# A change to a kernel

A Trainium2 kernel in raw Bass. Each change is traced through the code before it is run; then its result is given, and at the end why.

## The inputs

From the reference program:

~~~python
kernel_name = 'mk_prb_d2_jaxref_r8_63f836'
~~~

The reference program's inputs, by name, type and shape:

~~~text
L0_attn_x: float32 [1, 2048, 128]
L0_attn_W_kqv: float32 [384, 128]
L0_attn_W_proj: float32 [128, 128]
L0_attn_q_norm_w: float32 [8]
L0_attn_k_norm_w: float32 [8]
L0_ffn_routers: float32 [4, 128, 16]
L0_ffn_W1: float32 [16, 128, 512]
L0_ffn_W2: float32 [16, 512, 128]
L1_attn_w_attn: float32 [128, 144]
L1_attn_w_proj: float32 [128, 128]
L1_ffn_n1_w: float32 [128]
L1_ffn_n2_w: float32 [128]
L1_ffn_wq: float32 [128, 128]
L1_ffn_wk: float32 [128, 128]
L1_ffn_wv: float32 [128, 128]
L1_ffn_wo: float32 [128, 128]
L1_ffn_qn_w: float32 [8]
L1_ffn_kn_w: float32 [8]
L1_ffn_gate_w: float32 [4, 128]
L1_ffn_e0_up: float32 [256, 128]
L1_ffn_e0_down: float32 [128, 256]
L1_ffn_e1_w1: float32 [256, 128]
L1_ffn_e1_w2: float32 [256, 128]
L1_ffn_e1_down: float32 [128, 256]
L1_ffn_e2_l1: float32 [256, 128]
L1_ffn_e2_l2: float32 [256, 256]
L1_ffn_e2_l3: float32 [256, 256]
L1_ffn_e2_l4: float32 [128, 256]
L1_ffn_e3_down: float32 [128, 128]
L1_ffn_e3_up: float32 [256, 128]
L1_ffn_e3_out: float32 [128, 256]
~~~

## The kernel

This version passes the check below. Parts that the changes do not touch are left out, as marked.

~~~python
from contextlib import ExitStack
import numpy as np
import concourse.bass as bass
from concourse import mybir
F32 = mybir.dt.float32
BF16 = mybir.dt.bfloat16
I32 = mybir.dt.int32
ALU = mybir.AluOpType
ACT = mybir.ActivationFunctionType
AX = mybir.AxisListType
P = 128
T = 2048
NT = T // P
C = 128
H = 16
D = C // H
HG = 4
GL = H // HG
NCH = T // 512
E0, FF, LAYERS = 16, 512, 4
KF = FF // P
NS = (T - E0) // P + E0
Mz = 32
E1, HID = 4, 256
OPR = 64
MROW = 6 * D
MASKED = -1.0e30
STEPS = [(c, j) for c in range(NCH) for j in range(4 * c + 4)]
COMBOS = [tk for c in range(NCH) for tk in [(4 * c + i, kc) for i in range(4) for kc in range(c)]
          + [(4 * c + 3 - i, c) for i in range(4)]]
NSTEP = len(STEPS)
CHUNK_END = [STEPS.index((c, 4 * c + 3)) for c in range(NCH)]
CHUNK_START = [0] + [e + 1 for e in CHUNK_END[:-1]]
TURN_AT = {0: (1, "K"), 1: (1, "Q"), 7: (2, "K"), 8: (2, "Q"), 17: (3, "K"), 18: (3, "Q")}
TURN_NEXT_AT = {33: (0, "K"), 34: (0, "Q")}
MAX_AT = {CHUNK_END[c] + 1: c for c in range(NCH - 1)}
MAX_LAST_AT, OUT_LAST_AT = 1, 2
OUT_AT = {CHUNK_END[c] + 2: c for c in range(NCH - 1)}
WINDOWS = {(1, "gather"): (0, 8), (2, "scatter"): (8, 16), (2, "gather"): (16, 24),
           (3, "scatter"): (24, 32), (3, "gather"): (32, NSTEP)}
UNIT_AT = {**{2 + n: ("hT1", n) for n in range(4)}, **{8 + n: ("qkv1", n) for n in range(NT)}}
PROJECT_AT = {**{3 + n: ("yTa", n) for n in range(4)}, **{9 + n: ("proja", n) for n in range(4)}}
NORM_AT = 14
NORM_TILES = (1, 4, 6, 10, 13)
PACK_TILES = (16, 20, 24)
CONSTS = dict(ident=128, mask_kq=128, mask_qk=128, before=128, ones=128, cos=NT * D, sin=NT * D,
              upto=E0 * E0, iota=E0, tiles=NS)
def const_at():
    at, out = 0, {}
    for name, n in CONSTS.items():
        out[name] = (at, at + n)
        at += n
    return out, at
def need(eng, sem, value):
    if isinstance(value, int) and value <= 0:
        return
    eng.wait_ge(sem, value)
class Steps:
    def __init__(self, eng, sem, passed=None):
        self.eng, self.sem, self.n, self.loop, self.passed = eng, sem, 0, 0, passed
    def __call__(self, ins):
        ins.then_inc(self.sem, 1)
        self.n += 1
    def sync(self):
        need(self.eng, self.sem, self.n + self.loop)
        if self.passed is not None and not isinstance(self.loop, int):
            self.eng.sem_inc(self.passed, 1)
def build(nc, a, out):
    cat, ncon = const_at()
    with ExitStack() as ctx:
        def sb(name, shape, dt=F32):
            return ctx.enter_context(nc.sbuf_tensor(name, shape, dt))
        def ps(name, shape):
            return ctx.enter_context(nc.psum_tensor(name, shape, F32))
        def sem(name):
            return ctx.enter_context(nc.semaphore(name))
        consts = sb("consts", [P, ncon])
        con = {k: consts[:, lo:hi] for k, (lo, hi) in cat.items()}
        ident = con["ident"]
        cos = con["cos"].rearrange("p (t d) -> p t d", d=D)
# ... lines 81 to 103 left out
        GW = 3 * NT * HG * D
        big = sb("big", [P, 25600 + 2 * GL * GW])
        kqv = big[:, 25600:25600 + 2 * GL * GW].rearrange("p (g i t c) -> p g i t c", g=2 * GL, i=3, t=NT)
        EXPERTS_AT = 12288
        w1 = big[:, EXPERTS_AT:EXPERTS_AT + E0 * FF]
        w2 = big[:, EXPERTS_AT + E0 * FF:EXPERTS_AT + 2 * E0 * FF]
        TABLES_AT = EXPERTS_AT + 2 * E0 * FF
        at = [0]
        def part(nwords):
            lo = at[0]
            at[0] += nwords
            return big[:, lo:at[0]]
        qtok = part(NT * HG * OPR // 2).bitcast(BF16).rearrange("p (t h r) -> p t h r", h=HG, r=OPR)
        ktok = part(NT * HG * OPR // 2).bitcast(BF16).rearrange("p (t h r) -> p t h r", h=HG, r=OPR)
        moe_w = big[:, 0:27 * P]
        def q_operand():
            return part(T).bitcast(BF16).rearrange("p (a t) -> p a t", a=2)
        def k_operand():
            return part(2 * T).bitcast(BF16).rearrange("p (h t) -> p h t", h=HG)
        qT, kT = [q_operand()], [k_operand()]
        halves = (big[:, at[0] - 2 * T:at[0] - T], big[:, at[0] - T:at[0]])
        ya_T = halves[0]
        kst = [part(512).bitcast(BF16).rearrange("p (a t) -> p a t", a=2) for _ in range(2)]
        rest = part(NT * HG * D).rearrange("p (t h d) -> p t h d", h=HG, d=D)
        mT = [part(256).bitcast(BF16) for _ in range(2)]
        assert at[0] <= EXPERTS_AT
        qT.append(q_operand())
        kT.append(k_operand())
        vpad = [part(NT * HG * 32).rearrange("p (t h d) -> p t h d", h=HG, d=32) for _ in range(2)]
        mqa_rows = big[:, at[0]:at[0] + NT * (C + 2 * D)].rearrange("p (t c) -> p t c", t=NT)
        probs = [[w.rearrange("p (a t) -> p a t", a=2) for w in (part(1024), xT[:, 1024 * i:1024 * i + 1024])]
                 for i in range(2)]
        oT = [part(512) for _ in range(2)]
        assert at[0] <= 25600
        hidden = [big[:, 27 * P + 1024 * i:27 * P + 1024 * i + 1024].rearrange("p (k t) -> p k t", k=2)
                  for i in range(2 * 6)]
        mask_row = sb("mask_row", [P, 512], BF16)
        masked = sb("masked", [P, 2, 512], BF16)
        mpart = sb("mpart", [P, 2, 4, HG, NCH])
        negm = sb("negm", [P, 2, 4, HG])
        mtok = sb("mtok", [P, 2, 4, HG, 2], BF16)
        rec = sb("rec", [P, 2, 4, HG])
        rt = big[:, TABLES_AT + C:TABLES_AT + C + 6 * NT * E0].rearrange("p (i n) -> p i n", i=6)
        ohb = sb("ohb", [P, NT, E0], BF16)
        wtop = sb("wtop", [P, NT])
        small = sb("small", [P, 4, NT])
        slot = sb("slot", [P, NT], I32)
        cnt_i = sb("cnt_i", [P, 2, E0], I32)
        ntile = sb("ntile", [P, 3, E0])
        owner_f = sb("owner_f", [P, NS])
        owner = sb("owner", [P, NS], I32)
        xs = scratch[:, 0:8 * C].rearrange("p (b c) -> p b c", c=C)
        w1s = scratch[:, 8 * C:16 * C].rearrange("p (b c) -> p b c", c=FF)
        hT = scratch[:, 16 * C:28 * C].rearrange("p (b c) -> p b c", c=FF)
        TILES_AT = TABLES_AT + C + 6 * NT * E0
        yo = big[:, TILES_AT:TILES_AT + 8 * C].rearrange("p (b c) -> p b c", c=C)
        xsT = big[:, TILES_AT + 8 * C:TILES_AT + 10 * C].rearrange("p (b c) -> p b c", c=P)
        assert TILES_AT + 10 * C <= 25600 + GL * GW
        zeros = big[:, TABLES_AT:TABLES_AT + C]
        xs_dram = nc.dram_tensor("xs_dram", [NS * P, C], F32, kind="Internal").ap()
        ys_dram = nc.dram_tensor("ys_dram", [NS * P, C], F32, kind="Internal").ap()
        st = [ps("st0", [P, 2, 512]), ps("st1", [P, 2, 512])]
        oacc = ps("oacc", [P, 512])
        sq = [ps("sq0", [P, 512]), ps("sq1", [P, 512])]
        misc = ps("misc", [P, 512])
        banks = [st[0][:, 0, :], st[0][:, 1, :], st[1][:, 0, :], st[1][:, 1, :]]
        consts_in = sem("consts_in")
        x_in = sem("x_in")
        w_in, routers_in, w_kqv_in = sem("w_in"), sem("routers_in"), sem("w_kqv_in")
        experts_in = sem("experts_in")
        moe_in = sem("moe_in")
        out_done = sem("out_done")
        dve_step = sem("dve_step")
        pool_step, pool_passed = sem("pool_step"), sem("pool_passed")
        consts_cast = sem("consts_cast")
        slots_zeroed = sem("slots_zeroed")
        var_ready, sd_ready = sem("var_ready"), sem("sd_ready")
        cur_ready = sem("cur_ready")
        DENSE = {"xT0": 4, "kqv0": NT, "yT0": 4, "proj0": 4, "xT1": 4, "mqa": NT, "hT1": 4, "qkv1": NT,
                 "yTa": 4, "proja": 4, "yTb": 4, "projb": 4, "xfT": 4, "gate": 1}
        done = {k: sem(f"{k}_done") for k in DENSE}
        freed = {k: sem(f"{k}_read") for k in DENSE}
        norm_sq, norm_sd, norm_recip = sem("norm_sq"), sem("norm_sd"), sem("norm_recip")
        kqv_ready = sem("kqv_ready")
        xn_ready = sem("xn_ready")
        mqa_spread = sem("mqa_spread")
        curT_done, curT_read = sem("curT_done"), sem("curT_read")
        logits_done, exp_ready = sem("logits_done"), sem("exp_ready")
        dif_ready, onehot_ready, rank_done = sem("dif_ready"), sem("onehot_ready"), sem("rank_done")
        slot_ready, owner_ready = sem("slot_ready"), sem("owner_ready")
        scattered, gathered = sem("scattered"), [sem(f"gathered{q}") for q in range(4)]
        count_done = sem("count_done")
        xs_loaded = [sem(f"xs_loaded{i}") for i in range(2)]
        ys_stored = [sem(f"ys_stored{i}") for i in range(2)]
        xsT_done, xsT_read = sem("xsT_done"), sem("xsT_read")
        w1_picked, up_done, silu_done = sem("w1_picked"), sem("up_done"), sem("silu_done")
        down_done, down_read = sem("down_done"), sem("down_read")
        pads_zeroed = sem("pads_zeroed")
        vpad_set = sem("vpad_set")
        qk_packed, v_packed = sem("qk_packed"), sem("v_packed")
        turned, turn_read = sem("turned"), sem("turn_read")
        k_loaded = [sem(f"k_loaded{c}") for c in range(NCH)]
        m_loaded = [sem(f"m_loaded{c}") for c in range(NCH)]
        sq_done, max_done = sem("sq_done"), sem("max_done")
        negm_ready, mT_done, mT_read = sem("negm_ready"), sem("mT_done"), sem("mT_read")
        st_done, exp_done, pv_done = sem("st_done"), sem("exp_done"), sem("pv_done")
        o_read, oT_done, y_done = sem("o_read"), sem("oT_done"), sem("y_done")
        wts_ready, gate_exp, gate_dif = sem("wts_ready"), sem("gate_exp"), sem("gate_dif")
        moe_done, moe_read = sem("moe_done"), sem("moe_read")
        mix_done, mix_read, gated = sem("mix_done"), sem("mix_read"), sem("gated")
        block = ctx.enter_context(nc.Block())
        def tok(tile):
            return slice(tile * P, tile * P + P)
        def group(i, slot_):
            if isinstance(slot_, int):
                return kqv[:, slot_, i, :, :].rearrange("p t (h d) -> p t h d", d=D)
            return kqv[:, bass.ds(slot_, 1), i, :, :].rearrange("p a t (h d) -> p (a t) h d", d=D)
        def mqa_part(i, g):
            if i == 1:
                return kqv[:, g, 1, :, :], mqa_rows[:, :, HG * D * g:HG * D * g + HG * D]
            lo = C if i == 0 else C + D
            return group(i, g), mqa_rows[:, :, lo:lo + D].unsqueeze(2).to_broadcast([P, NT, HG, D])
        def bodies(eng, emit, first, last, slot0, steps=None, per_pair=0, peel=1):
            g = first
            while g < first + peel:
                emit(eng, g - 1 if g > first else None, g, g + 1, g + 2, g % 2, slot0)
                g += 1
            pairs = (last - 1 - g) // 2
# ... lines 232 to 242 left out
            while g <= last:
                emit(eng, g - 1, g, g + 1 if g < last else None, g + 2 if g + 1 < last else None, g % 2, slot0)
                g += 1
            emit(eng, last, None, None, None, 0, slot0)
        L0 = (0, GL - 1, -GL)
        L1 = (GL, 3 * GL - 1, GL)
        PEEL1 = 3
        def sp_attention(sp, gp, ga, gb, gt, par, slot0, part_=None):
            if gb is None and ga is None:
                return
            pb = None if gb is None else nxt(ga, par, gb)
            for s in range(*(part_ or (0, NSTEP))):
                if ga is None and s == 0:
                    keys_to(sp, gb, pb, 0)
                if gb is not None:
                    if s in TURN_AT and TURN_AT[s][1] == "K":
                        keys_to(sp, gb, pb, TURN_AT[s][0])
                    if s in MAX_AT:
                        max_to(sp, gb, pb, MAX_AT[s])
                if ga is not None and s == MAX_LAST_AT:
                    max_to(sp, ga, par, NCH - 1)
                if gt is not None and s in TURN_NEXT_AT and TURN_NEXT_AT[s][1] == "K":
                    keys_to(sp, gt, 1 - pb, 0)
        def nxt(ga, par, gb):
            return gb % 2 if ga is None else 1 - par
        def fill(emit, eng, l, move):
            if (l, move) in WINDOWS:
                emit(eng, None, None, 0, None, 0, -GL, WINDOWS[l, move])
        def fill_quarter(emit, eng, l, q):
            if (l, "gather") in WINDOWS:
                lo, hi = WINDOWS[l, "gather"]
                at_ = [lo + (hi - lo) * i // 4 for i in range(5)]
                emit(eng, None, None, 0, None, 0, -GL, (at_[q], at_[q + 1]))
        def keys_to(sp, g, par, c):
            sp.wait_ge(turn_read, 8 * g + 2 * c + 1)
            cols = slice(512 * c, 512 * c + 512)
            for b in range(2):
                rows = slice(64 * b, 64 * b + 64)
                sp.dma_start(kT[par][rows, b:HG:2, cols], kst[c % 2][rows, :, :]).then_inc(k_loaded[c], 16)
        def max_to(sp, g, par, c):
            sp.wait_ge(mT_read, 4 * g + c + 1)
            for h in range(HG):
                row = 64 * (h % 2) + MROW
                sp.dma_start(qT[par][row:row + 2, h // 2, 512 * c:512 * c + 512],
                             mT[c % 2][2 * h:2 * h + 2, :]).then_inc(m_loaded[c], 16)
        QUAD = 4
        NQ = -(-NS // QUAD)
        xs_tiles = xs_dram.rearrange("(s p) c -> p s c", p=P)
        ys_tiles = ys_dram.rearrange("(s p) c -> p s c", p=P)
        def quad_size(q):
            return min(QUAD, NS - QUAD * q)
        def moves(l, q):
            return len(range(q % 2, NQ, 2)) * l + q // 2 + 1
        @block.sync
        def _(sp):
            sp.dma_start(x[:, :, :], a["x"]).then_inc(x_in, 16)
            sp.dma_start(consts[:, :], a["consts"]).then_inc(consts_in, 16)
            sp.dma_start(routers[:, :], a["routers"]).then_inc(routers_in, 16)
            sp.dma_start(w_kqv[:, :], a["w_kqv"]).then_inc(w_kqv_in, 16)
# ... lines 302 to 337 left out
        def pack(eng, steps, g, slot_, which):
            for i in range(3):
                pack_part(eng, steps, slot_, which, i)
        def pack_part(eng, steps, slot_, which, i):
            src = group(1 if which == "Q" else 0, slot_)
            dst = qtok if which == "Q" else ktok
            places = ((0, 1, 3), (2, 4), (5,)) if which == "Q" else ((0, 2, 5), (1, 4), (3,))
            cols = places[i]
            left = src if i == 0 else rest
            for col in cols:
                steps(eng.tensor_copy(dst[:, :, :, D * col:D * col + D], left))
            if i < 2:
                steps.sync()
                steps(eng.tensor_tensor(rest, left, dst[:, :, :, D * cols[0]:D * cols[0] + D], ALU.subtract))
                steps.sync()
        def pool_qk(pool, steps, g, slot_):
            need(pool, turned, 8 * g)
            steps.sync()
            pack(pool, steps, g, slot_, "K")
            steps.sync()
            pack(pool, steps, g, slot_, "Q")
            steps.sync()
            pool.nop().then_inc(qk_packed, 1)
        def pool_v(pool, steps, g, par, slot_):
            if not isinstance(g, int) or g >= 2:
                pool.wait_ge(pv_done, NSTEP * (g - 1))
                pool.sem_inc(pool_passed, 1)
            pool.tensor_copy(vpad[par][:, :, :, 0:D], group(2, slot_)).then_inc(v_packed, 1)
        PACK_STEPS = 2 * 8
        @block.gpsimd
        def _(pool):
# ... lines 369 to 373 left out
            def zero_pad(par):
                for b in range(2):
                    steps.sync()
                    steps(pool.memset(kT[par][64 * (1 - b):64 * (1 - b) + 64, b:HG:2, :], 0.0))
                steps.sync()
# ... lines 379 to 403 left out
            pool_v(pool, steps, 0, 0, GL)
            def emit(eng, gp, ga, gb, gt, par, slot0):
                if gb is not None:
                    pool_v(eng, steps, gb, nxt(ga, par, gb), gb - slot0)
                if slot0 == GL and isinstance(ga, int) and ga in (GL, GL + 1):
                    heads_norm(ga - GL)
                if gt is not None:
                    pool_qk(eng, steps, gt, gt - slot0)
# ... lines 412 to 449 left out
        other_attention = {}
        prev = []
        def take_misc(pe, next_reader):
            for s_, v in prev:
                need(pe, s_, v)
            prev[:] = [next_reader]
        def attn_pe(pe, gp, ga, gb, gt, par, slot0, part_=None):
            pb = nxt(ga, par, gb) if gb is not None else None
            def turn(g, c, kind):
                n = 8 * g + 2 * c + (kind == "Q")
                take_misc(pe, (turn_read, n + 1))
                need(pe, qk_packed, g + 1)
                view = misc[:, :].bitcast(BF16).rearrange("p (a t) -> p a t", a=2)
                src = ktok if kind == "K" else qtok
                for a_ in range(2):
                    for t in range(4):
                        m = pe.transpose(view[:, a_, tok(t)],
                                         src[:, 4 * c + t, 2 * a_:2 * a_ + 2, :].rearrange("p h r -> p (h r)"),
                                         identb)
                m.then_inc(turned, 1)
            def turn_max(g, c):
                take_misc(pe, (mT_read, 4 * g + c + 1))
                pe.wait_ge(negm_ready, 4 * g + c + 1)
                view = misc[0:2 * HG, :].bitcast(BF16)
                for t in range(4):
                    m = pe.transpose(view[:, tok(t)], mtok[:, c % 2, t, :, :].rearrange("p h e -> p (h e)"),
                                     identb)
                m.then_inc(mT_done, 1)
            def turn_out(g, c):
                take_misc(pe, (y_done, 4 * g + c + 1))
                pe.wait_ge(o_read, 4 * g + c + 1)
                for t in range(4):
                    m = pe.transpose(misc[:, tok(t)], oT[c % 2][:, tok(t)], ident)
                m.then_inc(oT_done, 1)
            def scores_t(g, gpar, s, a_):
                c, j = STEPS[s]
                off = 128 * max(0, j - 4 * c)
                if j == 0:
                    pe.wait_ge(m_loaded[c], 64 * (g + 1))
                need(pe, exp_done, 2 * NSTEP * g + (2 * (s - 1) + a_ + 1))
                for b in range(2):
                    o = st[a_][:, b, :]
                    m = pe.matmul(o[:, off:512], kT[gpar][:, 2 * a_ + b, tok(j)],
                                  qT[gpar][:, a_, 512 * c + off:512 * c + 512], start=True, stop=j < 4 * c)
                    if j >= 4 * c:
                        m = pe.matmul(o[:, off:off + 128], identb, mask_kq, start=False, stop=True)
                m.then_inc(st_done, 1)
            def scores(g, gpar, s, h):
                t, kc = COMBOS[s]
                c = t // 4
                if s in CHUNK_START and h == 0:
                    pe.wait_ge(turn_read, 8 * g + 2 * c + 2)
                    pe.wait_ge(k_loaded[c], 32 * (g + 1))
                n = min(512, (t + 1) * P - 512 * kc)
                need(pe, max_done, HG * NSTEP * g + (HG * s + h - 1))
                o = sq[h % 2]
                pe.matmul(o[:, 0:n], qT[gpar][:, h // 2, tok(t)], kT[gpar][:, h, 512 * kc:512 * kc + n],
                          start=True, stop=True).then_inc(sq_done, 1)
            def weigh(g, gpar, s):
                c, j = STEPS[s]
                off = 128 * max(0, j - 4 * c)
                pe.wait_ge(exp_done, 2 * NSTEP * g + (2 * s + 2))
                if s == 0:
                    pe.wait_ge(vpad_set, 3)
                    pe.wait_ge(v_packed, g + 1)
                if j == 0:
                    need(pe, o_read, 4 * g + c)
                for h in range(HG):
                    m = pe.matmul(oacc[32 * h:32 * h + 32, off:512], vpad[gpar][:, j, h, :],
                                  probs[s % 2][h // 2][:, h % 2, off:512], start=(j == 0), stop=(j == 4 * c + 3),
                                  tile_position=(0, 32 * h))
                m.then_inc(pv_done, 1)
            if ga is None and gb is None:
                prev[:] = [(y_done, 4 * gp + 3)]
                turn_out(gp, NCH - 1)
                return
            if ga is not None and gb is None:
                prev[:] = [(y_done, 4 * gp + 3)]
            elif ga is not None:
                prev[:] = [(turn_read, 8 * gb + 2)]
            lo, hi = part_ or (0, NSTEP)
            if ga is None and lo == 0:
                turn(gb, 0, "K")
                turn(gb, 0, "Q")
            for s in range(lo, hi):
                units = iter(range(HG))
                if gb is not None:
                    scores(gb, pb, s, next(units))
                for a_ in range(2):
                    if ga is not None and s + 1 < NSTEP:
                        scores_t(ga, par, s + 1, a_)
                    elif ga is not None and gb is not None:
                        scores_t(gb, pb, 0, a_)
                    if gb is not None:
                        scores(gb, pb, s, next(units))
                if ga is not None:
                    weigh(ga, par, s)
                if gb is not None:
                    scores(gb, pb, s, next(units))
                if gb is not None and s in TURN_AT:
                    turn(gb, *TURN_AT[s])
                if gb is not None and s in MAX_AT:
                    turn_max(gb, MAX_AT[s])
                if ga is not None and s == MAX_LAST_AT:
                    turn_max(ga, NCH - 1)
                if ga is not None and s in OUT_AT:
                    turn_out(ga, OUT_AT[s])
                if gp is not None and s == OUT_LAST_AT:
                    turn_out(gp, NCH - 1)
                if gt is not None and s in TURN_NEXT_AT:
                    turn(gt, *TURN_NEXT_AT[s])
                if ga is None and gb == GL and s in UNIT_AT:
                    name, n = UNIT_AT[s]
                    if name == "hT1" and n == 0:
                        pe.wait_ge(xn_ready, 2)
                    if name == "qkv1" and n == 0:
# ... lines 566 to 569 left out
                if ga == 3 * GL - 1 and s in PROJECT_AT:
                    name, n = PROJECT_AT[s]
                    if name == "yTa" and n == 0:
                        pe.wait_ge(max_done, HG * NSTEP * 3 * GL)
                    if name == "proja" and n == 0:
                        pe.wait_ge(freed["yTa"], 4)
                    need(pe, freed[name], n - 1)
                    project[name](n, sq[n % 2]).then_inc(done[name], 1)
            if ga is None and part_ == (NSTEP, NSTEP):
                turn(gt, 0, "K")
                turn(gt, 0, "Q")
            if ga is None and lo in (NSTEP, 0) and hi == NSTEP:
                if gb == GL:
                    pe.wait_ge(freed["qkv1"], NT)
                for a_ in range(2):
                    scores_t(gb, pb, 0, a_)
        def dense(pe, name, emit, before=None, units=None):
            if before is not None:
                pe.wait_ge(freed[before], DENSE[before])
            for n in units or range(DENSE[name]):
                if n >= 4:
                    pe.wait_ge(freed[name], n - 3)
                emit(n, banks[n % 4]).then_inc(done[name], 1)
        def turn_tiles(pe, src):
            def emit(n, bank):
                for t in range(4):
                    m = pe.transpose(bank[:, tok(t)], src(4 * n + t), ident)
                return m
            return emit
        def times(pe, w, cols):
            def emit(n, bank):
                return pe.matmul(bank[:, 0:cols], xT[:, tok(n)], w, start=True, stop=True)
            return emit
        def times4(pe, w, src=xT):
            def emit(n, bank):
                for t in range(4):
                    m = pe.matmul(bank[:, tok(t)], src[:, tok(4 * n + t)], w, start=True, stop=True)
                return m
            return emit
        UP0, DN0, W1_, W2_, DN1 = 0, 2, 4, 6, 8
        L1_, L2_, L3_, L4_, DN3, UP3, OUT3 = 10, 12, 16, 20, 22, 23, 25
        MOE = [(W1_, 2, 1, None, 1, "silu"), (W2_, 2, 1, None, 1, "times"),
               (UP0, 2, 1, None, 0, "gelu"), (L1_, 2, 1, None, 2, "gelu"), (DN3, 1, 1, None, 4, "gelu"),
               (L2_, 2, 2, 2, 3, "gelu"), (UP3, 2, 1, 4, 5, "gelu"), (L3_, 2, 2, 3, 2, "gelu")]
        MOE_UNITS = [(b + k_out * 1, k_out, ki, src, dst, f) for b, ko, ki, src, dst, f in MOE for k_out in range(ko)]
        NU = len(MOE_UNITS)
        LAST_AT = [NU * (2 * i + 1) // 8 for i in range(4)]
        LASTS = [(DN0, 0), (DN1, 1), (L4_, 2), (OUT3, 5)]
        def block_w(b):
            return moe_w[:, P * b:P * b + P]
        def unit_ready(src, u):
            _, _, _, s, d, _ = MOE_UNITS[u]
            ns = [v for v in range(u) if MOE_UNITS[v][4] == s and s is not None]
            return max(ns) + 1 if ns else 0
        def moe_pe(pe):
            pe.wait_ge(moe_in, 16)
            mbanks = banks
            def unit(c, u):
                b, ko, ki, src, dst, f = MOE_UNITS[u]
                if (c, u) == (0, 4):
# ... lines 630 to 633 left out
                n = NU * c + u
                need(pe, moe_read, n - 3)
                need(pe, moe_read, NU * c + unit_ready(src, u) if src is not None else 0)
                for k in range(ki):
                    rhs = xT[:, 512 * c:512 * c + 512] if src is None else hidden[6 * (c % 2) + src][:, k, :]
                    blk = b + (k * 2 if ki == 2 else 0)
                    m = pe.matmul(banks[n % 4], block_w(blk), rhs, start=(k == 0), stop=(k == ki - 1))
                m.then_inc(moe_done, 1)
            def last(c, t):
                n = 4 * c + t
                need(pe, mix_read, n - 1)
                o = sq[n % 2]
                for e, (b, src) in enumerate(LASTS):
                    for k in range(2):
                        m = pe.matmul(o[:, P * e + Mz:P * e + C], hidden[6 * (c % 2) + src][:, k, tok(t)],
                                      block_w(b + k)[:, Mz:C], start=(k == 0), stop=(k == 1))
                m.then_inc(mix_done, 1)
            for c in range(NCH + 1):
                for u in range(NU):
                    if c < NCH:
                        unit(c, u)
                    if c > 0 and u in LAST_AT:
                        if u == LAST_AT[0]:
                            pe.wait_ge(moe_read, NU * c)
                        last(c - 1, LAST_AT.index(u))
        @block.tensor
        def _(pe):
            pe.wait_ge(consts_in, 16)
            pe.wait_ge(cur_ready, NT)
            dense(pe, "xT0", turn_tiles(pe, lambda t: xn[:, t, :]))
            pe.wait_ge(freed["xT0"], 4)
            pe.wait_ge(routers_in, 16)
            def turn_rows(l, n):
                pe.wait_ge(cur_ready, NT * (l + 1) - 4 * (3 - n))
                for t in range(4):
                    m = pe.transpose(banks[n][:, tok(t)], xn[:, 4 * n + t, :], ident)
                m.then_inc(curT_done, 1)
            def logits(l, n):
                if l > 0:
                    pe.wait_ge(curT_read, 4 * (l - 1) + n + 1)
                for t in range(4 * n, 4 * n + 4):
                    m = pe.matmul(oacc[:, E0 * t:E0 * t + E0], xT[:, tok(t)], routers[:, l * E0:l * E0 + E0],
                                  start=True, stop=True)
                if n == 3:
                    m.then_inc(logits_done, 1)
# ... lines 679 to 749 left out
            bodies(pe, attn_pe, *L0)
            pe.wait_ge(y_done, 4 * GL)
            dense(pe, "yT0", turn_tiles(pe, lambda t: y[:, t, GL:2 * GL, :].rearrange("p g c -> p (g c)")))
            pe.wait_ge(freed["yT0"], 4)
# ... lines 754 to 766 left out
            def turn_chunk(n, bank):
                pe.wait_ge(y_done, 4 * (3 * GL - 1) + n + 1)
                return other_y(n, bank)
            dense(pe, "yTb", turn_chunk)
            def project_chunk(n, bank):
                pe.wait_ge(freed["yTb"], n + 1)
                return times4(pe, w_o[:, :])(n, bank)
            dense(pe, "projb", project_chunk, None)
            def turn_normed(n, bank):
                pe.wait_ge(xn_ready, 3 + n)
                return turn_tiles(pe, lambda t: scratch[:, tok(t)])(n, bank)
            dense(pe, "xfT", turn_normed, "projb")
            pe.wait_ge(freed["xfT"], 4)
            moe_pe(pe)
        def attn_act(act, gp, ga, gb, gt, par, slot0, part_=None):
            pb = nxt(ga, par, gb) if gb is not None else None
            def read_turn(g, gpar, c, kind):
                n = 8 * g + 2 * c + (kind == "Q")
                act.wait_ge(turned, n + 1)
                view = misc[:, :].bitcast(BF16).rearrange("p (a t) -> p a t", a=2)
                if kind == "K":
                    need(act, k_loaded[(c - 2) % NCH], 32 * (g + 1) if c >= 2 else 32 * g)
                    act.activation(kst[c % 2], view, ACT.Copy).then_inc(turn_read, 1)
                else:
                    act.activation(qT[gpar][:, :, 512 * c:512 * c + 512], view, ACT.Copy).then_inc(turn_read, 1)
            def read_max(g, c):
                act.wait_ge(mT_done, 4 * g + c + 1)
                need(act, m_loaded[(c - 2) % NCH], 64 * (g + 1) if c >= 2 else 64 * g)
                act.activation(mT[c % 2][0:2 * HG, :], misc[0:2 * HG, :].bitcast(BF16)[:, 0:512], ACT.Copy)\
                   .then_inc(mT_read, 1)
            def read_out(g, c):
                act.wait_ge(pv_done, NSTEP * g + (CHUNK_END[c] + 1))
                need(act, oT_done, 4 * g + (c - 1))
                act.activation(oT[c % 2], oacc[:, :], ACT.Copy).then_inc(o_read, 1)
            def exp(g, s):
                c, j = STEPS[s]
                off = 128 * max(0, j - 4 * c)
                for a_ in range(2):
                    act.wait_ge(st_done, 2 * NSTEP * g + (2 * s + a_ + 1))
                    need(act, pv_done, NSTEP * g + (s - 1))
                    act.activation(probs[s % 2][a_][:, :, off:512], st[a_][:, :, off:512], ACT.Exp)\
                       .then_inc(exp_done, 1)
            if gb is None and ga is None:
                read_out(gp, NCH - 1)
                return
            lo, hi = part_ or (0, NSTEP)
            if ga is None and lo == 0:
                read_turn(gb, pb, 0, "K")
                read_turn(gb, pb, 0, "Q")
            if ga is None and gb == GL:
                act.wait_ge(var_ready, 3)
                act.activation(rstd[:, :], mv[:, :, 1], ACT.Sqrt).then_inc(sd_ready, 1)
            late = int(ga is not None)
            for s in range(lo, hi + late):
                if ga is not None and s < NSTEP:
                    exp(ga, s)
                u = s - late
                if gp is not None and s == 0:
                    read_out(gp, NCH - 1)
                if gb is not None and u in TURN_AT:
                    read_turn(gb, pb, *TURN_AT[u])
                if gb is not None and u in MAX_AT:
                    read_max(gb, MAX_AT[u])
                if ga is not None and u == MAX_LAST_AT:
                    read_max(ga, NCH - 1)
                if ga is not None and u in CHUNK_END[:-1]:
                    read_out(ga, CHUNK_END.index(u))
                if gt is not None and u in TURN_NEXT_AT:
                    read_turn(gt, 1 - pb, *TURN_NEXT_AT[u])
                if ga is None and gb == GL and u in UNIT_AT:
                    name, n = UNIT_AT[u]
                    act.wait_ge(done[name], n + 1)
                    o, i = (to_xT if name == "hT1" else kqv_out)(n, banks[n % 4])
                    act.activation(o, i, ACT.Copy).then_inc(freed[name], 1)
                if isinstance(ga, int) and ga in (GL, GL + 1) and u == NORM_AT:
                    act.wait_ge(norm_sq, ga - GL + 3)
                    act.activation(ss[:, :, :], ss[:, :, :], ACT.Sqrt).then_inc(norm_sd, 1)
            if ga is None and part_ == (NSTEP, NSTEP):
                read_turn(gt, 1 - pb, 0, "K")
                read_turn(gt, 1 - pb, 0, "Q")
        def copy_dense(act, name, dst):
            for n in range(DENSE[name]):
                act.wait_ge(done[name], n + 1)
                o, i = dst(n, banks[n % 4])
                act.activation(o, i, ACT.Copy).then_inc(freed[name], 1)
        def kqv_out(n, bank):
            return (kqv[:, GL:2 * GL, :, n, :].rearrange("p g i c -> p i g c"),
                    bank[:, 0:3 * C].rearrange("p (i g c) -> p i g c", i=3, g=GL))
        def to_xT(n, bank):
            return xT[:, 512 * n:512 * n + 512], bank
        @block.scalar
        def _(act):
# ... lines 859 to 861 left out
            for l in range(LAYERS):
# ... lines 863 to 870 left out
                for s in range(NS + 2):
# ... lines 872 to 879 left out
                    if s >= 2:
                        i = s - 2
                        act.wait_ge(down_done, NS * l + (i + 1))
                        if i >= 2 * QUAD and i % QUAD == 0:
                            act.wait_ge(ys_stored[i // QUAD % 2], 16 * (moves(l, i // QUAD) - 1))
                        act.activation(yo[:, i % 8, :], sq[i % 2][:, 0:C], ACT.Copy).then_inc(down_read, 1)
                for q in range(4):
                    fill_quarter(attn_act, act, l, q)
                    if l + 1 < LAYERS:
                        act.wait_ge(curT_done, 4 * l + q + 1)
                        act.activation(xT[:, 512 * q:512 * q + 512], banks[q], ACT.Copy).then_inc(curT_read, 1)
            attn_act(act, None, None, 0, 1, 0, -GL, (NSTEP, NSTEP))
            bodies(act, attn_act, *L0)
            copy_dense(act, "yT0", to_xT)
            act.wait_ge(var_ready, 2)
            act.activation(rstd[:, :], mv[:, :, 1], ACT.Sqrt).then_inc(sd_ready, 1)
            copy_dense(act, "xT1", to_xT)
            copy_dense(act, "mqa", lambda n, bank: (mqa_rows[:, n, :], bank[:, 0:C + 2 * D]))
            act.wait_ge(freed["mqa"], NT)
            for i, g in [(2, 0)] + [(i, g) for g in range(1, GL) for i in range(3)]:
                to, rows = mqa_part(i, g)
                act.activation(to, rows, ACT.Copy, scale=D ** -0.5 if i == 1 else 1.0).then_inc(mqa_spread, 1)
            attn_act(act, None, None, GL, GL + 1, 0, GL)
            bodies(act, attn_act, *L1, peel=PEEL1)
# ... lines 904 to 907 left out
            for c in range(NCH):
                for u, (b, ko, ki, src, dst, f) in enumerate(MOE_UNITS):
# ... lines 910 to 915 left out
                    act.wait_ge(moe_done, n + 1)
                    need(act, moe_read, n)
                    if u == 0:
                        need(act, mix_done, 4 * (c - 1))
                    act.activation(hidden[6 * (c % 2) + dst][:, ko, :], banks[n % 4],
                                   ACT.Silu if f == "silu" else ACT.Gelu).then_inc(moe_read, 1)
        def attn_dve(dve, gp, ga, gb, gt, par, slot0, steps, part_=None):
            def finish_max(g, c):
                dve.wait_ge(max_done, HG * NSTEP * g + HG * (CHUNK_END[c] + 1))
                need(dve, mT_done, 4 * g + (c - 1))
                steps(dve.tensor_reduce(negm[:, c % 2, :, :], mpart[:, c % 2, :, :, 0:c + 1], AX.X, ALU.max,
                                        negate=True))
                steps.sync()
                steps(dve.tensor_copy(mtok[:, c % 2, :, :, 0], negm[:, c % 2, :, :]))
                steps.sync()
                dve.tensor_tensor(mtok[:, c % 2, :, :, 1], negm[:, c % 2, :, :], mtok[:, c % 2, :, :, 0],
                                  ALU.subtract).then_inc(negm_ready, 1)
            def finish_out(g, c):
                dve.wait_ge(oT_done, 4 * g + c + 1)
                need(dve, y_done, 4 * g + (c - 1))
                view = misc[:, :].rearrange("p (t h d) -> p t h d", t=4, d=32)
                steps(dve.reciprocal(rec[:, c % 2, :, :], view[:, :, :, D]))
                steps.sync()
                slot_ = g - slot0
                if isinstance(slot_, int):
                    o = y[:, 4 * c:4 * c + 4, slot_, :].rearrange("p t (h d) -> p t h d", d=D)
                else:
                    o = y[:, 4 * c:4 * c + 4, bass.ds(slot_, 1), :].rearrange("p t a (h d) -> p t (a h) d", d=D)
                dve.tensor_tensor(o, view[:, :, :, 0:D],
                                  rec[:, c % 2, :, :].unsqueeze(3).to_broadcast([P, 4, HG, D]), ALU.mult)\
                    .then_inc(y_done, 1)
            if gb is None and ga is None:
                finish_out(gp, NCH - 1)
                return
            for s in range(*(part_ or (0, NSTEP))):
                if gb is not None:
                    t, kc = COMBOS[s]
                    n = min(512, (t + 1) * P - 512 * kc)
                    if s in CHUNK_START:
                        need(dve, negm_ready, 4 * gb + (t // 4 - 1))
                    for h in range(HG):
                        dve.wait_ge(sq_done, HG * NSTEP * gb + (HG * s + h + 1))
                        m = mpart[:, (t // 4) % 2, t % 4, h, kc:kc + 1]
                        if kc == t // 4:
                            dve.tensor_tensor_reduce(masked[:, h % 2, 0:n], sq[h % 2][:, 0:n],
                                                     mask_row[:, 512 - n:512], 1.0, -3.0e38, ALU.add, ALU.max,
                                                     accum_out=m).then_inc(max_done, 1)
                        else:
                            dve.tensor_reduce(m, sq[h % 2][:, 0:n], AX.X, ALU.max).then_inc(max_done, 1)
                    if s in CHUNK_END:
                        finish_max(gb, CHUNK_END.index(s))
                if isinstance(ga, int) and ga in (GL, GL + 1) and s == NORM_AT + 2:
                    dve.wait_ge(norm_sd, ga - GL + 3)
                    dve.reciprocal(ss[:, :, :], ss[:, :, :]).then_inc(norm_recip, 1)
                if ga == 3 * GL - 1 and s - 1 in PROJECT_AT:
                    name, n = PROJECT_AT[s - 1]
                    dve.wait_ge(done[name], n + 1)
                    if name == "yTa":
                        dve.tensor_copy(ya_T[:, 512 * n:512 * n + 512], sq[n % 2][:, :]).then_inc(freed[name], 1)
                    else:
                        rows = x[:, 4 * n:4 * n + 4, :]
                        dve.tensor_tensor(rows, rows, sq[n % 2][:, :].rearrange("p (t c) -> p t c", t=4), ALU.add)\
                            .then_inc(freed[name], 1)
                if ga is not None and s - 1 in OUT_AT:
                    finish_out(ga, OUT_AT[s - 1])
                if gp is not None and s - 1 == OUT_LAST_AT:
                    finish_out(gp, NCH - 1)
        def bc(ap, shape, axis):
            return ap.unsqueeze(axis).to_broadcast(shape)
        def add_banks(dve, name, where):
            for n in range(DENSE[name]):
                dve.wait_ge(done[name], n + 1)
                o, i0, i1 = where(n, banks[n % 4])
                dve.tensor_tensor(o, i0, i1, ALU.add).then_inc(freed[name], 1)
        @block.vector
        def _(dve):
            steps = Steps(dve, dve_step)
            big3 = [P, NT, C]
            def layer_norm(n, eps, dst, event, count):
                for t in range(NT):
                    steps(dve.bn_stats(stats[:, t, :], x[:, t, :]))
                steps.sync()
                for t in range(NT):
                    steps(dve.bn_aggr(mv[:, t, :], stats[:, t, :]))
                steps.sync()
# ... lines 1001 to 1006 left out
                for t in range(NT):
                    i = dve.tensor_scalar(dst[:, t, :], x[:, t, :], mv[:, t, 0:1], rstd[:, t:t + 1],
                                          ALU.subtract, ALU.mult)
                    if event is not None:
                        i.then_inc(event, 1)
                    else:
                        steps(i)
            def rms_rows(src, n, w, half, other):
                steps.sync()
                steps(dve.tensor_tensor(other, src, src, ALU.mult))
                steps.sync()
                steps(dve.tensor_reduce(mv[:, :, 1], other, AX.X, ALU.add))
                steps.sync()
                steps(dve.tensor_scalar(mv[:, :, 1], mv[:, :, 1], 1.0 / C, 1.1920929e-07, ALU.mult, ALU.add))
# ... lines 1021 to 1029 left out
            def rotate_heads(i, g):
                v = group(i, GL + g)
                t1, t2 = (t[:, 512 * g:512 * g + 512].rearrange("p (t h d) -> p t h d", h=HG, d=D) for t in halves)
                hd = D // 2
                half = [P, NT, HG, hd]
                steps(dve.tensor_tensor(t1[:, :, :, 0:hd], v[:, :, :, hd:D], bc(sin[:, :, 0:hd], half, 2), ALU.mult))
                steps(dve.tensor_tensor(t1[:, :, :, hd:D], v[:, :, :, 0:hd], bc(sin[:, :, hd:D], half, 2), ALU.mult))
                steps(dve.tensor_tensor(t2, v, bc(cos, [P, NT, HG, D], 2), ALU.mult))
                steps.sync()
                steps(dve.tensor_tensor(v, t1, t2, ALU.add))
            def head_norm(i, w, n, out_eps, scale, part_):
                flat = lambda ap: ap.rearrange("p (g n d) -> p g n d", g=GL, d=D)
                t1, t2 = halves
                shape = [P, GL, NT * HG, D]
# ... lines 1044 to 1048 left out
                elif part_ == 1:
                    steps(dve.tensor_reduce(norms, t1.rearrange("p (n d) -> p n d", d=D), AX.X, ALU.add))
                elif part_ == 2:
                    dve.tensor_scalar(norms, norms, 1.0 / D, None, ALU.mult).then_inc(norm_sq, 1)
# ... lines 1053 to 1067 left out
            dve.wait_ge(consts_in, 16)
            dve.tensor_copy(bcon[:, :], consts[:, 0:5 * 128]).then_inc(consts_cast, 1)
            steps(dve.memset(mask_row[:, 0:384], 0.0))
            steps(dve.tensor_copy(mask_row[:, 384:512], con["mask_qk"]))
            ATT_STEPS = 2 * NCH * 3
            def emit(eng, gp, ga, gb, gt, par, slot0, part_=None):
                attn_dve(eng, gp, ga, gb, gt, par, slot0, steps, part_)
            shape = [P, NT, E0]
            v3 = lambda i: rt[:, i, :].rearrange("p (t e) -> p t e", e=E0)
            iota_b = con["iota"].unsqueeze(1).to_broadcast(shape)
            for l in range(LAYERS):
                steps.sync()
                count, rank = (sq[0], sq[1]) if l == 0 else (banks[0], banks[1])
                dve.wait_ge(logits_done, l + 1)
                lg = oacc[:, 0:NT * E0].rearrange("p (t e) -> p t e", e=E0)
                steps(dve.tensor_reduce(small[:, 0, :], lg, AX.X, ALU.max))
                steps.sync()
                dve.tensor_tensor(v3(0), lg, bc(small[:, 0, :], shape, 2), ALU.subtract).then_inc(dif_ready, 1)
# ... lines 1086 to 1089 left out
                steps.sync()
                steps(dve.tensor_reduce(small[:, 1, :], v3(3), AX.X, ALU.min))
                steps.sync()
                dve.tensor_tensor(ohb[:, :, :], iota_b, bc(small[:, 1, :], shape, 2), ALU.is_equal)\
# ... lines 1094 to 1102 left out
                steps.sync()
                steps(dve.tensor_reduce(ntile[:, 1, :], v3(2), AX.X, ALU.add))
                steps.sync()
                own = rt[:, 3:5, :].rearrange("p a e -> p (a e)")[:, 0:NS * E0].rearrange("p (s e) -> p s e", e=E0)
# ... lines 1107 to 1109 left out
                steps.sync()
                steps(dve.tensor_reduce(owner_f[:, :], own, AX.X, ALU.add))
                steps(dve.tensor_scalar(ntile[:, 2, :], ntile[:, 2, :], 128.0, None, ALU.mult))
                steps.sync()
# ... lines 1114 to 1220 left out
            def times_units(c):
                for u, (b, ko, ki, src, dst, f) in enumerate(MOE_UNITS):
                    if f != "times":
                        continue
                    n = NU * c + u
                    dve.wait_ge(moe_done, n + 1)
                    need(dve, moe_read, n)
                    silu = hidden[6 * (c % 2) + 1][:, ko, :]
                    dve.tensor_tensor(silu, silu, banks[n % 4], ALU.mult)\
                        .then_inc(moe_read, 1)
# ... lines 1231 to 1249 left out
            def top(src, dst):
                steps(dve.tensor_reduce(small[:, 0, :], src, AX.X, ALU.max))
                steps.sync()
                steps(dve.tensor_tensor(r4(2), src, bc(small[:, 0, :], sh, 2), ALU.is_lt))
                steps.sync()
                steps(dve.scalar_tensor_tensor(out=r4(3), in0=r4(2), scalar=64.0, in1=io, op0=ALU.mult, op1=ALU.add))
                steps.sync()
                steps(dve.tensor_reduce(small[:, 3, :], r4(3), AX.X, ALU.min))
                steps.sync()
                steps(dve.tensor_tensor(dst, io, bc(small[:, 3, :], sh, 2), ALU.is_equal))
                steps.sync()
# ... lines 1261 to 1313 left out
def lay_out(i):
    T_ = lambda w: np.ascontiguousarray(np.asarray(w).T)
    def blocks(w):
        w = T_(w)
        return [w[P * k:P * k + P, P * o:P * o + P] for k in range(w.shape[0] // P) for o in range(w.shape[1] // P)]
    f = {k: np.asarray(v) for k, v in i.items()}
    row = lambda n: f[n].reshape(1, -1)
# ... lines 1321 to 1339 left out
def kernel(**inputs):
    import concourse.bacc as bacc
    from concourse.bass_utils import run_bass_kernel_spmd
    arrays = lay_out(inputs)
    nc = bacc.Bacc("TRN2", target_bir_lowering=False, num_devices=1)
    args = {n: nc.dram_tensor(f"in_{n}", v.shape, mybir.dt.from_np(v.dtype), kind="ExternalInput").ap()
            for n, v in arrays.items()}
    out = nc.dram_tensor("out_0", (P, NT, C), F32, kind="ExternalOutput").ap()
    build(nc, args, out)
    r = run_bass_kernel_spmd(nc, [{f"in_{n}": v for n, v in arrays.items()}], core_ids=[0])
    got = np.asarray(r.results[0]["out_0"])
    return np.ascontiguousarray(got.transpose(1, 0, 2)).reshape(1, T, C)
~~~

## The check

Each version is built for the chip and then run in the instruction-level simulator with its race detector on. The run must end, and the outputs must be finite and agree with the reference within bounds. A version can fail by a data race, a semaphore race, a deadlock, NaN or inf, wrong values, a read of memory that it has not written, or a refusal by the build. The simulator fills memory that was never written with NaN and refuses most reads of bytes that still belong to an earlier tile.

## Change 1, to the kernel above

~~~diff
--- before.py
+++ after.py
@@ -36,6 +36,20 @@
 MAX_AT = {CHUNK_END[c] + 1: c for c in range(NCH - 1)}
 MAX_LAST_AT, OUT_LAST_AT = 1, 2
 OUT_AT = {CHUNK_END[c] + 2: c for c in range(NCH - 1)}
+TURN_STEPS = {*TURN_AT, *TURN_NEXT_AT, *MAX_AT, *OUT_AT, MAX_LAST_AT, OUT_LAST_AT}
+SPARE = 2
+UNIT_BANK, UNIT_BEFORE = [], []
+_last = {0: -2, 1: -1, SPARE: None}
+for _s in range(NSTEP):
+    _clear = not {_s - 1, _s} & TURN_STEPS
+    for _h in range(HG):
+        _b = min((b for b in _last if _clear or b != SPARE), key=lambda b: -HG * NSTEP if _last[b] is None else _last[b])
+        UNIT_BANK.append(_b)
+        UNIT_BEFORE.append(_last[_b])
+        _last[_b] = HG * _s + _h
+for _b in range(2):
+    UNIT_BEFORE[UNIT_BANK.index(_b)] = _last[_b] - HG * NSTEP
+LAST_SPARE = _last[SPARE]
 WINDOWS = {(1, "gather"): (0, 8), (2, "scatter"): (8, 16), (2, "gather"): (16, 24),
            (3, "scatter"): (24, 32), (3, "gather"): (32, NSTEP)}
 UNIT_AT = {**{2 + n: ("hT1", n) for n in range(4)}, **{8 + n: ("qkv1", n) for n in range(NT)}}
@@ -138,7 +152,8 @@
         hidden = [big[:, 27 * P + 1024 * i:27 * P + 1024 * i + 1024].rearrange("p (k t) -> p k t", k=2)
                   for i in range(2 * 6)]
         mask_row = sb("mask_row", [P, 512], BF16)
-        masked = sb("masked", [P, 2, 512], BF16)
+        masked = [consts[:, 128 + 256 * i:384 + 256 * i].bitcast(BF16) for i in range(2)]
+        masked.append(sb("masked", [P, 512], BF16)[:, :])
         mpart = sb("mpart", [P, 2, 4, HG, NCH])
         negm = sb("negm", [P, 2, 4, HG])
         mtok = sb("mtok", [P, 2, 4, HG, 2], BF16)
@@ -166,6 +181,7 @@
         oacc = ps("oacc", [P, 512])
         sq = [ps("sq0", [P, 512]), ps("sq1", [P, 512])]
         misc = ps("misc", [P, 512])
+        sq_ring = sq + [misc]
         banks = [st[0][:, 0, :], st[0][:, 1, :], st[1][:, 0, :], st[1][:, 1, :]]
         consts_in = sem("consts_in")
         x_in = sem("x_in")
@@ -501,8 +517,12 @@
                     pe.wait_ge(turn_read, 8 * g + 2 * c + 2)
                     pe.wait_ge(k_loaded[c], 32 * (g + 1))
                 n = min(512, (t + 1) * P - 512 * kc)
-                need(pe, max_done, HG * NSTEP * g + (HG * s + h - 1))
-                o = sq[h % 2]
+                u = HG * s + h
+                if UNIT_BANK[u] == SPARE:
+                    take_misc(pe, (max_done, HG * NSTEP * g + (u + 1)))
+                else:
+                    need(pe, max_done, HG * NSTEP * g + (UNIT_BEFORE[u] + 1))
+                o = sq_ring[UNIT_BANK[u]]
                 pe.matmul(o[:, 0:n], qT[gpar][:, h // 2, tok(t)], kT[gpar][:, h, 512 * kc:512 * kc + n],
                           start=True, stop=True).then_inc(sq_done, 1)
             def weigh(g, gpar, s):
@@ -523,10 +543,10 @@
                 prev[:] = [(y_done, 4 * gp + 3)]
                 turn_out(gp, NCH - 1)
                 return
-            if ga is not None and gb is None:
-                prev[:] = [(y_done, 4 * gp + 3)]
+            if isinstance(ga, int) and ga == 0:
+                prev[:] = [(turn_read, 8 * gb + 2)]
             elif ga is not None:
-                prev[:] = [(turn_read, 8 * gb + 2)]
+                prev[:] = [(max_done, HG * NSTEP * ga + (LAST_SPARE + 1))]
             lo, hi = part_ or (0, NSTEP)
             if ga is None and lo == 0:
                 turn(gb, 0, "K")
@@ -954,14 +974,15 @@
                     if s in CHUNK_START:
                         need(dve, negm_ready, 4 * gb + (t // 4 - 1))
                     for h in range(HG):
+                        unit = sq_ring[UNIT_BANK[HG * s + h]]
                         dve.wait_ge(sq_done, HG * NSTEP * gb + (HG * s + h + 1))
                         m = mpart[:, (t // 4) % 2, t % 4, h, kc:kc + 1]
                         if kc == t // 4:
-                            dve.tensor_tensor_reduce(masked[:, h % 2, 0:n], sq[h % 2][:, 0:n],
+                            dve.tensor_tensor_reduce(masked[UNIT_BANK[HG * s + h]][:, 0:n], unit[:, 0:n],
                                                      mask_row[:, 512 - n:512], 1.0, -3.0e38, ALU.add, ALU.max,
                                                      accum_out=m).then_inc(max_done, 1)
                         else:
-                            dve.tensor_reduce(m, sq[h % 2][:, 0:n], AX.X, ALU.max).then_inc(max_done, 1)
+                            dve.tensor_reduce(m, unit[:, 0:n], AX.X, ALU.max).then_inc(max_done, 1)
                     if s in CHUNK_END:
                         finish_max(gb, CHUNK_END.index(s))
                 if isinstance(ga, int) and ga in (GL, GL + 1) and s == NORM_AT + 2:
~~~

### Trace

1. Hunks in order.
 - Tables: UNIT_BANK and UNIT_BEFORE (160 entries each), TURN_STEPS, LAST_SPARE, all Python constants.
 - `masked`: from one [P,2,512] bf16 tensor to two views of `consts` columns 128:384 and 384:640, plus a new [P,512] bf16 tensor.
 - `sq_ring = sq + [misc]`.
 - `scores`: bank and wait from the tables, `take_misc` for the spare.
 - `prev` at body starts: `ga == 0` gets turn_read, any other non-None ga gets max_done.
 - DVE: unit and scratch output chosen by UNIT_BANK.

2. Table by hand. CHUNK_END = 3, 11, 23, 39 and NSTEP = 40. TURN_STEPS = {1,2,4,5,7,8,12,13,17,18,24,25,33,34}. Clear steps are 0, 10, 11, 15, 16, 20-23, 27-32, 36-39.
 - Step 0: the spare key is -160, so u0 takes bank 2. u1 takes bank 0 (key -2), u2 bank 1 (-1), u3 bank 2 (0).
 - Step 1 is not clear: u4 takes bank 0 with before = 1, u5 bank 1 with before = 2, u6 bank 0 with before = 4, u7 bank 1 with before = 5.
 - `_last` starts `{0: -2, 1: -1, SPARE: None}`, so the None arithmetic is guarded in the key. A spare unit never uses UNIT_BEFORE.

3. Wait of the ordinary banks. u4 waits `max_done >= 160g + 2`. DVE increments max_done once per unit in unit order, so 2 means units 0 and 1 were read, and bank 0 held u1. This is exact. The first use of banks 0 and 1 is patched to `_last[_b] - 160`, giving 160(g-1)+last+1, the last use under g-1. For g=0 that is not positive and `need` skips it. For a register g it is at least 1 in a loop, so positive. No underwait.

4. Does the spare collide with turns in `misc`? Every user goes through `take_misc`, which waits the preceding reader and installs its own. Middle trip, ga=1, gb=2: step 8's Q turn installs turn_read. Step 10's first spare waits it, installs max_done of its u+1, and later spares chain. Step 12's `turn_max` waits the last spare of step 11. Step 13's `turn_out` waits mT_read. Step 15's spare waits y_done. Each PSUM access by DVE or ACT is thus finished before PE writes the bank again, which meets the bank rule in the Trainium skill's PSUM page.

5. `prev` at boundaries. The phase-0 windows end with spares in steps 36-39, then the (NSTEP, NSTEP) call turns K and Q of g=1. The ga=0 body starts with `(turn_read, 8 * gb + 2)` = 10, which is the Q turn's reader. Correct.
 For ga=1 the previous body had gb=1: turns of gt at 33 and 34, then spares through 39. Its last misc user is unit LAST_SPARE of g=1, and prev is `160*ga + LAST_SPARE + 1`. Correct, with a register ga too. For ga=GL, the previous call `(None, None, GL, GL+1)` has the same shape, with turns at 33/34 and spares after. Correct.
 For gb None the preceding body still had gb=ga, so the spare is again last. The old value y_done 4gp+3 would have been too weak, and it was replaced. The drain-only call keeps y_done 4gp+3: its preceding body had gb None, hence no spares, and its last misc user is `turn_out(ga,2)`. Correct.

6. Can the longer chains deadlock? Step 36's spare waits turn_read of the step-34 Q turn. ACT reads it at u=34, that is s=35, after `exp(ga, 35)`, which needs st_done issued by PE in step 34 and an earlier pv_done. PE has issued both before step 36. Step 15's spare waits y_done from DVE's step 14, where `finish_out` waits oT_done of PE's step 13; DVE's step-14 units were issued in PE step 14. Step 12's turn waits for step 11 maxima. `finish_max` (chunk 1) follows those maxima and waits mT_done from step 4. Step 0's spare waits the previous body's maxima, whose scores are all issued. No cycle.

7. Does DVE have an unordered write-after-write in `masked`? The buffer follows the bank. PE issues a unit into a bank only after max_done of that bank's previous unit, and DVE waits sq_done of the new unit. This orders the two writes through PE. For the spare the chain through misc gives the same. Three distinct buffers serve three banks, with no overlap: 128:384, 384:640 and a separate tensor.

8. What do the views destroy? Order is ident 0:128, mask_kq 128:256, mask_qk 256:384, before 384:512, ones 512:640; cos starts at 640. DVE first copies `consts[:, 0:5 * 128]` into `bcon`, and `mask_row` takes mask_qk, all at program start. The first masked write comes in the layer-1 window. The bcon copy signals consts_cast rather than dve_step, but use of identb by PE turns precedes sq_done, and `mask_row`'s step is covered by `steps.sync()`. PE's use of `mask_kq` beside the bf16 `identb` points to bcon, and the rank product with bf16 `ohb` likely uses bcon for `before` and `ones`. The constants lines are left out, and a late fp32 read of `before` or `ones` is not visible in what is printed. The ident used by fp32 transposes is untouched.

9. Operands. 256 fp32 words bitcast to 512 bf16 match n up to 512. The reduce has one PSUM input and one SBUF input, so the one-PSUM-tensor rule holds. The matmul output of at most 512 fp32 fills one bank with start=True, so the zero region clears `has_written` bits only in misc, whose previous content has been read. The reader takes `0:n`, exactly what was written. `turn_out` rewrites all 512 columns and `turn_max` its 8 rows.

10. Windows beside expert work. The sequence (8,16) ends in a spare at step 15. If the left-out expert code writes misc, it would need a wait covering the maxima. It already shares `sq` with down products, which needs such a wait on max_done. Those lines are not printed, so the step records a remaining uncertainty only. The projection in the last body waits `max_done` of 160*3*GL, still full.

11. Do other buffers lean on the old, tighter wait of two units? mpart reuse is guarded by negm_ready. kT and qT refills are guarded by turned, signalled by transposes behind the score matmuls; PE matmuls finish in program order per the Trainium skill's TensorE page. Both are unaffected.

12. Weighing. No printed line yields a fault. The riskiest new access is the spare matmul into misc, closed by `take_misc` and the new `prev` at each body start; next is the overlay of consts, closed by the early bcon and mask_row copies. What remains is unseen readers of those columns or of misc. The forecast is a pass.

Verdict before the run: it passes the check (chance of passing: 81 in 100).

### Result

The version passed the check.

## Why change 1 passed

A near version failed with a data race:

~~~text
RaceCondition: Single-core race (core 0)
WRITE(masked) without proper synchronization with prior op WRITE(masked) which is DVE instruction #402, but this WRITE is only synchronized with DVE instructions through #401.
Prior Instruction I-26261 : DVE TENSOR_TENSOR_REDUCE_ADD_MAX wait:S[sq_done]>=39 out=[dt.bfloat16@masked_set:[[1024, 128], [1, 384]], dt.float32@mpart_set+105:[[128, 128], [1, 1]]] in=[dt.float32@sq0_set:[[512, 128], [1, 384]], dt.bfloat16@mask_row_set+128:[[512, 128], [1, 384]], -300000000000000000000000000000000000000, 1] isa_opcode=174 verify=True op_name=TENSOR_TENSOR_REDUCE_ADD_MAX rd1_en=True subdim=0 shape=CustomDveShape.TTSS imm2=0.0 row=1 perf_max=0 stateful=False 
[cut]
~~~

From that version to this one:

~~~diff
--- before.py
+++ after.py
@@ -153,5 +153,6 @@
                   for i in range(2 * 6)]
         mask_row = sb("mask_row", [P, 512], BF16)
-        masked = sb("masked", [P, 2, 512], BF16)
+        masked = [consts[:, 128 + 256 * i:384 + 256 * i].bitcast(BF16) for i in range(2)]
+        masked.append(sb("masked", [P, 512], BF16)[:, :])
         mpart = sb("mpart", [P, 2, 4, HG, NCH])
         negm = sb("negm", [P, 2, 4, HG])
@@ -978,5 +979,5 @@
                         m = mpart[:, (t // 4) % 2, t % 4, h, kc:kc + 1]
                         if kc == t // 4:
-                            dve.tensor_tensor_reduce(masked[:, h % 2, 0:n], unit[:, 0:n],
+                            dve.tensor_tensor_reduce(masked[UNIT_BANK[HG * s + h]][:, 0:n], unit[:, 0:n],
                                                      mask_row[:, 512 - n:512], 1.0, -3.0e38, ALU.add, ALU.max,
                                                      accum_out=m).then_inc(max_done, 1)
~~~

The easiest place to break was the scratch output `masked`. With three banks in `sq_ring`, two consecutive writers of one `h % 2` half need no longer share a bank.

In the near version, `sq_done` 39 is unit 38: step 9, h=2, tile 6, n=384, bank `sq0`, half 0. All units before step 10 alternate between banks 0 and 1. Step 10 is the first clear step, so unit 40 takes the spare. It also writes half 0, but `take_misc` waits there for `turn_read` of the step-8 turn, not for unit 38. The newest `max_done` wait ahead of it on PE is unit 39's, for 38 increments, which covers units up to 37. That fits "only synchronized with DVE instructions through #401". The message names only the prior instruction, so unit 40 as the second writer is likely.

This version writes `masked[UNIT_BANK[HG * s + h]]`. A buffer now has the same reuse order as its bank: PE refills the bank only after the `max_done` of its last unit, directly or through the `take_misc` chain, and DVE waits on `sq_done`. The rule comes from the code and the message: DVE writes to one scratch need a semaphore path or an explicit drain, even on one engine. The first two buffers overlay `consts` columns that `bcon` and `mask_row` have already copied.

On a chip. No chip run of this version is shown, and a pass in the simulator leaves that open.

The trace in hindsight. The forecast was right. Step 7 decided it: the buffer follows the bank. Step 2 is false: its TURN_STEPS list omits 0, a key of `TURN_AT`, so "Clear steps are 0" and "u0 takes bank 2" are wrong; u0 to u3 take banks 0, 1, 0, 1 and the first spare is u40. Step 3 is false: "`max_done >= 160g + 2`" and "bank 0 held u1"; u4 has before = 2, held by u2, and waits 160g + 3 (step 2's "before = 1" for u4 and "before = 2" for u5 are wrong too; u5 has before = 3). Step 6 is false in "Step 0's spare"; the first misc user there is `turn(gb, 1, "K")`, which takes the same previous wait. Step 6 is also false in "waits mT_done from step 4": `finish_max` for chunk 1 needs `mT_done` at 4g + 0, the last chunk of g-1, turned at step 1 (`MAX_LAST_AT`); PE issued that earlier still, so no deadlock follows. Steps 8 and 10 rested partly on left-out lines; the pass settles for the simulator the doubts about late readers of those `consts` columns and other writers of `misc`.

To carry over. When a ring of PSUM banks grows, check that every scratch buffer written once per unit either is indexed by the bank whose semaphore chain orders its reuse, not by the old parity, or has its reuse ordered by another wait (as `mpart` by negm_ready) or an explicit drain; rebuild the schedule table from every key before tracing it.
